# A change to a kernel

A Trainium2 kernel in Tile for eight cores. Each change is traced through the code before it is run; then its result is given, and at the end why.

## The inputs

From the reference program:

~~~python
kernel_name = 'mk_decoder_postln_d1_seqx_r8_4e3a69'
~~~

The reference program's inputs, by name, type and shape, before any split over the cores:

~~~text
x: bfloat16 [64, 128, 128]
ctx_768: bfloat16 [64, 77, 96]
L0_attn_Wq: bfloat16 [128, 128]
L0_attn_bq: bfloat16 [128]
L0_attn_Wk: bfloat16 [128, 128]
L0_attn_bk: bfloat16 [128]
L0_attn_Wv: bfloat16 [128, 128]
L0_attn_bv: bfloat16 [128]
L0_attn_Wo: bfloat16 [128, 128]
L0_attn_bo: bfloat16 [128]
L0_xattn_Wq: bfloat16 [128, 128]
L0_xattn_bq: bfloat16 [128]
L0_xattn_Wk: bfloat16 [96, 128]
L0_xattn_bk: bfloat16 [128]
L0_xattn_Wv: bfloat16 [96, 128]
L0_xattn_bv: bfloat16 [128]
L0_ffn_w_router: bfloat16 [128, 8]
L0_ffn_w_gating: bfloat16 [128, 8]
L0_ffn_w_gate: bfloat16 [8, 128, 512]
L0_ffn_w_up: bfloat16 [8, 128, 512]
L0_ffn_w_down: bfloat16 [8, 512, 128]
~~~

## The kernel

This version passes the check below. Lines that stand in the diff are not repeated here, as marked.

~~~python
from concourse import mybir
import concourse.bass as bass
from concourse.masks import make_identity
BF = mybir.dt.bfloat16
F32 = mybir.dt.float32
ALU = mybir.AluOpType
ACT = mybir.ActivationFunctionType
AX = mybir.AxisListType
ALLC = ("core_a", "core_b", "hbm")
def input_shard_spec():
    return {"x": (ALLC, None, None), "ctx_768": (ALLC, None, None)}
def kernel(tc, ins, outs):
# ... lines 13 to 23 stand in the diff
        tc.sbuf_pool(name="hbuf", bufs=4) as hp,
# ... lines 25 to 45 stand in the diff
        bvx_bc = cp.tile([128, 128], BF, name="bvx_bc")
        nc.sync.dma_start(out=bvx_bc[:], in_=ins["L0_xattn_bv"][:].partition_broadcast(128))
        wr = cp.tile([128, 16], BF, name="wr")
        nc.sync.dma_start(out=wr[:, 0:8], in_=ins["L0_ffn_w_router"][:, :])
        nc.sync.dma_start(out=wr[:, 8:16], in_=ins["L0_ffn_w_gating"][:, :])
# ... lines 51 to 287 stand in the diff
            for b in range(GB):
                T.matmul(py[:, b, :], lhsT=oT[:, b, :], rhs=woT, start=True, stop=True)
            r1 = wp.tile([128, GB, 128], F32, tag="r", name="r1")
            V.tensor_tensor(out=r1[:], in0=py[:], in1=xb[:, bs, :], op=ALU.add)
            x1 = wp.tile([128, GB, 128], BF, tag="x1", name="x1")
            layernorm(r1, x1)
            p = ps("A", [128, GB, 128], BF)
            for b in range(GB):
                T.transpose(p[:, b, :], x1[:, b, :], ident[:])
            x1T = wp.tile([128, GB, 128], BF, tag="x1T", name="x1T")
            S.copy(out=x1T[:], in_=p[:])
            x1b = wp.tile([128, GB, 128], BF, tag="x1b", name="x1b")
            G.tensor_tensor(out=x1b[:], in0=x1[:], in1=bvx_bc[:].unsqueeze(1).to_broadcast([128, GB, 128]), op=ALU.add)
            s2 = ps("A", [128, GB, 77])
# ... lines 302 to 335 stand in the diff
                T.matmul(pr[:, b].rearrange("p a e -> p (a e)"), lhsT=x2T[:, b, :], rhs=wr[:], start=True, stop=True)
            mr = wp.tile([128, GB, 2], F32, tag="mr", name="mr")
# ... lines 338 to 346 stand in the diff
            t1 = wp.tile([128, GB], F32, tag="t1", name="t1")
# ... lines 348 to 389 stand in the diff
~~~

## The check

Each version is built for the chip and then run in the instruction-level simulator with its race detector on. The run must end, and the outputs must be finite and agree with the reference within bounds. A version can fail by a data race, a semaphore race, a deadlock, NaN or inf, wrong values, a read of memory that it has not written, or a refusal by the build. The simulator fills memory that was never written with NaN and refuses most reads of bytes that still belong to an earlier tile. Tile gives a tile its slot at its first write; tiles of one tag take their slots in the order in which the code first writes them, while other ready work may be reordered; a deadlock over slots is found when the kernel is built.

## Change 1, to the kernel above

~~~diff
--- before.py
+++ after.py
@@ -13,11 +13,14 @@
     nc = tc.nc
     V, S, G, T = nc.vector, nc.scalar, nc.gpsimd, nc.tensor
     out = outs[0]
-    NB = 8
-    GB = 4
+    NB, GB, NG = 8, 2, 4
     PADT = 144
     sc1 = 8 ** -0.5
     sc2 = 128 ** -0.5
+    def after(later, earlier):
+        tc.add_manual_dep(later.ins, earlier.ins.name,
+                          mybir.DependencyInfo(mybir.DependencyClass.NoSync, mybir.DependencyReason.DATA),
+                          reason="activation table order")
     with (
         tc.sbuf_pool(name="const", bufs=1) as cp,
         tc.sbuf_pool(name="work", bufs=2) as wp,
@@ -25,21 +28,28 @@
         tc.psum_pool(name="ps", bufs=1) as pp,
         tc.tile_pool(name="dram", bufs=1, space=bass.MemoryType.DRAM) as dp,
     ):
-        def ps(tag, shape, dt=F32, bufs=3, name=None):
-            return pp.tile(shape, dt, tag=tag, bufs=bufs, name=name or tag)
+        BUFS = {"A": 3, "g": 2, "u": 2, "acc": 1}
+        def ps(tag, shape, dt=F32):
+            return pp.tile(shape, dt, tag=tag, bufs=BUFS[tag], name=tag)
         x_sb = cp.tile([128, NB, 128], BF, name="x_sb")
-        nc.sync.dma_start(out=x_sb[:], in_=ins["x"][:].rearrange("b t d -> t b d"))
+        xv = ins["x"][:].rearrange("b t d -> t b d")
+        nc.sync.dma_start(out=x_sb[:, 0:4], in_=xv[:, 0:4])
         wnat = cp.tile([128, 5, 128], BF, name="wnat")
-        for i, n in enumerate(["L0_attn_Wq", "L0_attn_Wk", "L0_attn_Wv", "L0_attn_Wo", "L0_xattn_Wq"]):
-            nc.scalar.dma_start(out=wnat[:, i, :], in_=ins[n][:, :])
+        nc.scalar.dma_start(out=wnat[:, 2, :], in_=ins["L0_attn_Wv"][:, :])
+        nc.sync.dma_start(out=x_sb[:, 4:8], in_=xv[:, 4:8])
+        nc.scalar.dma_start(out=wnat[:, 1, :], in_=ins["L0_attn_Wk"][:, :])
+        nc.sync.dma_start(out=wnat[:, 0, :], in_=ins["L0_attn_Wq"][:, :])
+        cols = cp.tile([128, 3], BF, name="cols")
+        nc.scalar.dma_start(out=cols[:, 0:1], in_=ins["L0_attn_bq"][:].unsqueeze(1))
         ctx_sb = cp.tile([77, NB, 96], BF, name="ctx_sb")
+        nc.sync.dma_start(out=wnat[:, 3, :], in_=ins["L0_attn_Wo"][:, :])
+        nc.sync.dma_start(out=wnat[:, 4, :], in_=ins["L0_xattn_Wq"][:, :])
         nc.sync.dma_start(out=ctx_sb[:], in_=ins["ctx_768"][:].rearrange("b t d -> t b d"))
         wkx = cp.tile([96, 128], BF, name="wkx")
         nc.sync.dma_start(out=wkx[:], in_=ins["L0_xattn_Wk"][:, :])
         wvx = cp.tile([96, 128], BF, name="wvx")
         nc.sync.dma_start(out=wvx[:], in_=ins["L0_xattn_Wv"][:, :])
-        cols = cp.tile([128, 3], BF, name="cols")
-        for i, n in enumerate(["L0_attn_bq", "L0_attn_bv", "L0_xattn_bq"]):
+        for i, n in ((1, "L0_attn_bv"), (2, "L0_xattn_bq")):
             nc.sync.dma_start(out=cols[:, i:i + 1], in_=ins[n][:].unsqueeze(1))
         bo_bc = cp.tile([128, 128], BF, name="bo_bc")
         nc.sync.dma_start(out=bo_bc[:], in_=ins["L0_attn_bo"][:].partition_broadcast(128))
@@ -51,237 +61,239 @@
         wg = cp.tile([128, 8, 512], BF, name="wg")
         wu = cp.tile([128, 8, 512], BF, name="wu")
         wd = cp.tile([128, 8, 4, 128], BF, name="wd")
-        nc.sync.dma_start(out=wg[:], in_=ins["L0_ffn_w_gate"][:].rearrange("e h f -> h e f"))
-        nc.sync.dma_start(out=wu[:], in_=ins["L0_ffn_w_up"][:].rearrange("e h f -> h e f"))
-        nc.sync.dma_start(out=wd[:], in_=ins["L0_ffn_w_down"][:].rearrange("e (c p) h -> p e c h", p=128))
         ident = cp.tile([128, 128], BF, name="ident")
         make_identity(nc, ident[:])
+        perm = cp.tile([128, 3, 3, 16], BF, name="perm")
+        V.memset(perm[:, 2], 0.0)
+        V.tensor_copy(out=perm[:, 0:2], in_=ident[:, 0:96].rearrange("p (c i d) -> p c d i", c=2, d=3))
+        V.tensor_copy(out=perm[:, 2, :, 0:10], in_=ident[:, 96:126].rearrange("p (i d) -> p d i", d=3))
+        V.tensor_copy(out=perm[:, 2, 0:2, 10], in_=ident[:, 126:128])
+        vl = cp.tile([128, 16, 17, 9], BF, name="vl")
+        vb = cp.tile([128, 2, 8, 8, 17 * 9 + 1], BF, name="vb")
+        G.memset(vl[:, :, :, 8:9], 1.0)
         maskh = cp.tile([128, 16], F32, name="maskh")
         G.memset(maskh[:], 1.0)
         G.affine_select(out=maskh[:], in_=maskh[:], compare_op=ALU.is_ge, fill=0.0, base=0,
                         pattern=[[-8, 16]], channel_multiplier=1)
         G.affine_select(out=maskh[:], in_=maskh[:], compare_op=ALU.is_ge, fill=0.0, base=7,
                         pattern=[[8, 16]], channel_multiplier=-1)
-        nhalf = cp.tile([128, 4], F32, name="nhalf")
+        nhalf = cp.tile([128, GB], F32, name="nhalf")
         G.memset(nhalf[:], -0.5)
-        xT = cp.tile([128, NB, 128], BF, name="xT")
-        xA = cp.tile([128, NB, 3, 3, 16], BF, name="xA")
-        V.memset(xA[:, :, 2, :, :], 0.0)
+        G.memset(vb[:].rearrange("p a b c f -> p (a b c f)").bitcast(F32), 0.0)
         QeL = cp.tile([128, NB, 4, 2, 16], BF, name="QeL")
         QoL = cp.tile([128, NB, 4, 2, 16], BF, name="QoL")
         QeA = cp.tile([128, 36, 2, 16], BF, name="QeA")
         QoA = cp.tile([128, 36, 2, 16], BF, name="QoA")
-        for q in (QeL, QoL, QeA, QoA):
-            G.memset(q[:], 0.0)
+        V.memset(QeL[:, :, :, 1, :], 0.0)
+        V.memset(QoL[:, :, :, 0, :], 0.0)
+        V.memset(QeA[:, :, 1, :], 0.0)
+        V.memset(QoA[:, :, 0, :], 0.0)
         Kbd = cp.tile([128, 16, NB, PADT], BF, name="Kbd")
         for b in range(NB):
             G.memset(Kbd[:, :, b, 128:PADT], 0.0)
-        vbl = cp.tile([128, 2, 8, 8, 72], BF, name="vbl")
-        vba = cp.tile([128, 2, 8, 8, 82], BF, name="vba")
-        G.memset(vbl[:].bitcast(F32), 0.0)
-        G.memset(vba[:].bitcast(F32), 0.0)
-        PTe = cp.tile([128, 9, 2, 4, 2, 16], BF, name="PTe")
-        PTo = cp.tile([128, 9, 2, 4, 2, 16], BF, name="PTo")
-        V.memset(PTe[:].bitcast(F32), 0.0)
-        V.memset(PTo[:].bitcast(F32), 0.0)
+        NS = 6
+        PTe = cp.tile([128, NS, 2, 4, 2, 16], BF, name="PTe")
+        PTo = cp.tile([128, NS, 2, 4, 2, 16], BF, name="PTo")
+        G.memset(PTe[:, :, :, :, 1, :], 0.0)
+        G.memset(PTo[:, :, :, :, 0, :], 0.0)
+        xT = cp.tile([128, NB, 128], BF, name="xT")
+        xA = cp.tile([128, NB * PADT], BF, name="xA")
         wT = cp.tile([128, 5, 128], BF, name="wT")
-        for i in range(5):
-            p = ps("A", [128, 128], BF)
-            T.transpose(p[:], wnat[:, i, :], ident[:])
-            V.tensor_copy(out=wT[:, i, :], in_=p[:])
         wqT, wkT, wvT, woT, wqxT = [wT[:, i, :] for i in range(5)]
-        for g in range(2):
-            p = ps("A", [128, GB, 128], BF)
-            for b in range(GB):
-                T.transpose(p[:, b, :], x_sb[:, g * GB + b, :], ident[:])
-            bs = slice(g * GB, (g + 1) * GB)
-            V.tensor_copy(out=xT[:, bs, :], in_=p[:])
-            for c in range(2):
-                S.copy(out=xA[:, bs, c], in_=xT[:, bs, 48 * c:48 * c + 48].rearrange("p b (i d) -> p b d i", d=3))
-            S.copy(out=xA[:, bs, 2, :, 0:10], in_=xT[:, bs, 96:126].rearrange("p b (i d) -> p b d i", d=3))
-            S.copy(out=xA[:, bs, 2, 0:2, 10], in_=xT[:, bs, 126:128])
+        pf = perm[:].rearrange("p c d i -> p (c d i)")
+        def xtrans(g4):
+            p = ps("A", [128, 4, 128], BF)
+            for b in range(4):
+                T.transpose(p[:, b, :], x_sb[:, 4 * g4 + b, :], ident[:])
+            V.tensor_copy(out=xT[:, 4 * g4:4 * g4 + 4, :], in_=p[:])
+            for b0 in (4 * g4, 4 * g4 + 2):
+                p = ps("u", [128, 2, PADT])
+                for b in range(2):
+                    T.matmul(p[:, b, :], lhsT=x_sb[:, b0 + b, :], rhs=pf, start=True, stop=True)
+                S.copy(out=xA[:, b0 * PADT:(b0 + 2) * PADT], in_=p[:].rearrange("p b t -> p (b t)"))
+        def wtrans(lst):
+            p = ps("A", [128, len(lst), 128], BF)
+            for j, i in enumerate(lst):
+                T.transpose(p[:, j, :], wnat[:, i, :], ident[:])
+            V.tensor_copy(out=wT[:, lst[0]:lst[-1] + 1, :], in_=p[:])
+        xtrans(0)
+        wtrans([1, 2])
+        SL = {}
+        for b in range(8):
+            SL[("L", b)] = b if b < 4 else 8 + b - 4
+        for t in range(9):
+            SL[("A", t)] = 4 + t if t < 4 else 12 + t - 4
+        def vproj(q):
+            lst = [("L", 4 * q + i) for i in range(4)]
+            pv = ps("A", [128, 4, 128])
+            for j, (_, b) in enumerate(lst):
+                T.matmul(pv[:, j, :], lhsT=xT[:, b, :], rhs=wvT, start=True, stop=True)
+            s0 = SL[lst[0]]
+            S.copy(out=vl[:, :, s0:s0 + 4, 0:8], in_=pv[:].rearrange("p t (h d) -> p h t d", h=16))
+            for t0, t1 in (((0, 4),) if q == 0 else ((4, 8), (8, 9))):
+                pv = ps("u", [128, 4, 128])
+                for t in range(t0, t1):
+                    T.matmul(pv[:, t - t0, :], lhsT=xA[:, 128 * t:128 * t + 128], rhs=wvT, start=True, stop=True)
+                s0 = SL[("A", t0)]
+                S.copy(out=vl[:, :, s0:s0 + t1 - t0, 0:8],
+                       in_=pv[:, 0:t1 - t0].rearrange("p t (h d) -> p h t d", h=16))
+            s0, s1 = (0, 8) if q == 0 else (8, 17)
+            f = slice(9 * s0, 9 * s1)
+            dv = dp.tile([8, 16, 16, 9 * (s1 - s0)], BF, name=f"dv{q}")
+            nc.sync.dma_start(out=dv[:].rearrange("c k h f -> (c k) h f"),
+                              in_=vl[:].rearrange("p h s d -> p h (s d)")[:, :, f])
+            for h in range(16):
+                hf, h8 = divmod(h, 8)
+                eng = nc.sync if h % 2 == 0 else nc.gpsimd
+                eng.dma_start(out=vb[16 * h8:16 * h8 + 16, hf, h8, :, f],
+                              in_=dv[:, :, h, :].rearrange("c k f -> k c f"))
+        def kproj(q):
+            bs = slice(4 * q, 4 * q + 4)
+            pk = ps("A", [128, 4, 128])
+            T.matmul(pk[:], lhsT=wkT, rhs=xT[:, bs, :], start=True, stop=True)
+            ksb = wp.tile([128, 4, 128], BF, tag="ksb", name="ksb")
+            V.tensor_copy(out=ksb[:], in_=pk[:])
+            for h in range(16):
+                if h % 3 == 2:
+                    S.activation(out=Kbd[:, h, bs, 0:128], in_=ksb[:], func=ACT.Copy, scale=maskh[:, h:h + 1])
+                else:
+                    V.tensor_scalar(out=Kbd[:, h, bs, 0:128], in0=ksb[:], scalar1=maskh[:, h:h + 1],
+                                    scalar2=None, op0=ALU.mult)
+        def qproj(q):
+            bs = slice(4 * q, 4 * q + 4)
+            pq = ps("A", [128, 4, 4, 2, 16])
+            T.matmul(pq[:], lhsT=wqT, rhs=xT[:, bs, :], start=True, stop=True)
+            V.tensor_scalar(out=QeL[:, bs, :, 0, :], in0=pq[:, :, :, 0, :], scalar1=cols[:, 0:1], scalar2=None, op0=ALU.add)
+            S.activation(out=QoL[:, bs, :, 1, :], in_=pq[:, :, :, 1, :], func=ACT.Identity, bias=cols[:, 0:1])
+            for hh in range(2):
+                m0 = q * 18 + hh * 9
+                pq = ps("u", [128, 9, 2, 16])
+                T.matmul(pq[:], lhsT=wqT, rhs=xA[:, m0 * 32:m0 * 32 + 288], start=True, stop=True)
+                V.tensor_scalar(out=QeA[:, m0:m0 + 9, 0, :], in0=pq[:, :, 0, :], scalar1=cols[:, 0:1], scalar2=None, op0=ALU.add)
+                S.activation(out=QoA[:, m0:m0 + 9, 1, :], in_=pq[:, :, 1, :], func=ACT.Identity, bias=cols[:, 0:1])
+        vproj(0)
+        wtrans([0])
+        kproj(0)
+        qproj(0)
+        xtrans(1)
+        wtrans([3, 4])
         bv2 = cp.tile([128, 128], BF, name="bv2")
         V.tensor_scalar(out=bv2[:], in0=cols[:, 1:2].to_broadcast([128, 128]), scalar1=2.0, scalar2=None, op0=ALU.mult)
         pb = ps("A", [128, 128])
         T.matmul(pb[:], lhsT=bv2[:], rhs=woT, start=True, stop=True)
-        bof = cp.tile([128, 128], F32, name="bof")
+        bof = cp.tile([128, 128], BF, name="bof")
         V.tensor_tensor(out=bof[:], in0=pb[:], in1=bo_bc[:], op=ALU.add)
         xb = cp.tile([128, NB, 128], BF, name="xb")
-        V.tensor_tensor(out=xb[:], in0=x_sb[:], in1=bof[:].unsqueeze(1).to_broadcast([128, NB, 128]), op=ALU.add)
-        xAf = xA[:].rearrange("p b c d i -> p (b c d i)")
-        vl = cp.tile([128, 16, 8, 9], BF, name="vl")
-        va = cp.tile([128, 16, 9, 9], BF, name="va")
-        G.memset(vl[:], 1.0)
-        G.memset(va[:], 1.0)
-        for g in range(2):
-            bs = slice(g * GB, (g + 1) * GB)
-            pv = ps("A", [128, GB, 128])
-            for b in range(GB):
-                T.matmul(pv[:, b, :], lhsT=xT[:, g * GB + b, :], rhs=wvT, start=True, stop=True)
-            S.copy(out=vl[:, :, bs, 0:8], in_=pv[:].rearrange("p b (h d) -> p h b d", h=16))
-        for t0, t1 in ((0, 4), (4, 8), (8, 9)):
-            pv = ps("A", [128, 4, 128])
-            for t in range(t0, t1):
-                T.matmul(pv[:, t - t0, :], lhsT=xAf[:, 128 * t:128 * t + 128], rhs=wvT, start=True, stop=True)
-            S.copy(out=va[:, :, t0:t1, 0:8], in_=pv[:, 0:t1 - t0].rearrange("p t (h d) -> p h t d", h=16))
-        dvl = dp.tile([8, 16, 16, 72], BF, name="dvl")
-        dva = dp.tile([8, 16, 16, 81], BF, name="dva")
-        nc.gpsimd.dma_start(out=dvl[:].rearrange("c k h f -> (c k) h f"), in_=vl[:].rearrange("p h b d -> p h (b d)"))
-        nc.gpsimd.dma_start(out=dva[:].rearrange("c k h f -> (c k) h f"), in_=va[:].rearrange("p h t d -> p h (t d)"))
-        for h in range(16):
-            hf, h8 = divmod(h, 8)
-            eng = nc.sync if h % 2 == 0 else nc.gpsimd
-            eng.dma_start(out=vbl[16 * h8:16 * h8 + 16, hf, h8, :, :], in_=dvl[:, :, h, :].rearrange("c k f -> k c f"))
-            eng.dma_start(out=vba[16 * h8:16 * h8 + 16, hf, h8, :, 0:81], in_=dva[:, :, h, :].rearrange("c k f -> k c f"))
-        for g in range(2):
-            bs = slice(g * GB, (g + 1) * GB)
-            pq = ps("A", [128, GB, 4, 2, 16])
-            T.matmul(pq[:], lhsT=wqT, rhs=xT[:, bs, :], start=True, stop=True)
-            for par, Q in ((0, QeL), (1, QoL)):
-                V.tensor_scalar(out=Q[:, bs, :, par, :], in0=pq[:, :, :, par, :],
-                                scalar1=cols[:, 0:1], scalar2=None, op0=ALU.add)
-            for hh in range(2):
-                m0 = g * 18 + hh * 9
-                pq = ps("A", [128, 9, 2, 16])
-                T.matmul(pq[:], lhsT=wqT, rhs=xAf[:, m0 * 32:m0 * 32 + 288], start=True, stop=True)
-                for par, Q in ((0, QeA), (1, QoA)):
-                    V.tensor_scalar(out=Q[:, m0:m0 + 9, par, :], in0=pq[:, :, par, :],
-                                    scalar1=cols[:, 0:1], scalar2=None, op0=ALU.add)
-            pk = ps("A", [128, GB, 128])
-            T.matmul(pk[:], lhsT=wkT, rhs=xT[:, bs, :], start=True, stop=True)
-            ksb = wp.tile([128, GB, 128], BF, tag="ksb", name="ksb")
-            S.copy(out=ksb[:], in_=pk[:])
-            for h in range(16):
-                V.tensor_scalar(out=Kbd[:, h, bs, 0:128], in0=ksb[:], scalar1=maskh[:, h:h + 1],
-                                scalar2=None, op0=ALU.mult)
+        G.tensor_tensor(out=xb[:], in0=x_sb[:], in1=bof[:].unsqueeze(1).to_broadcast([128, NB, 128]), op=ALU.add)
+        osb = cp.tile([128, 17, 16, 8], BF, name="osb")
+        exps = []
+        def chunk(kind, t, j):
+            if kind == "L":
+                return t, slice(16 * j, 16 * j + 16)
+            b, a = divmod(8 * t + j, 9)
+            c, d = divmod(a, 3)
+            return b, slice(48 * c + d, 48 * c + d + 46, 3)
+        slot_ctr = [0]
+        def unit(tl):
+            n = len(tl)
+            sp = ps("g", [128, 2, 16, 16])
+            for j, (kind, t) in enumerate(tl):
+                for cg in range(4):
+                    o = sp[32 * cg:32 * cg + 32, j, :, :]
+                    for par in range(2):
+                        b0, ts = chunk(kind, t, 2 * cg + par)
+                        q = (QeL, QoL)[par][:, t, cg] if kind == "L" else (QeA, QoA)[par][:, 4 * t + cg]
+                        T.matmul(o, lhsT=q.rearrange("p a i -> p (a i)"), rhs=Kbd[:, :, b0, ts],
+                                 start=j == 0 and par == 0, stop=True, skip_group_check=True)
+            mx = wp.tile([128, 2, 16], BF, tag="mx", name="mx")
+            with nc.allow_low_precision(reason="row max rounded to bf16"):
+                V.tensor_reduce(out=mx[:, 0:n], in_=sp[:, 0:n], axis=AX.X, op=ALU.max, negate=True)
+            T.matmul(sp[:, 0:n], lhsT=ident[:], rhs=mx[:, 0:n].unsqueeze(3).to_broadcast([128, n, 16, 16]),
+                     start=False, stop=True, skip_group_check=True)
+            pe = wp.tile([128, 2, 16, 16], BF, tag="pe", name="pe")
+            exps.append(S.activation(out=pe[:, 0:n], in_=sp[:, 0:n], func=ACT.Exp, scale=sc1))
+            pt = ps("u", [128, 2, 2, 4, 2, 16], BF)
+            for j in range(n):
+                for hf in range(2):
+                    T.transpose(pt[:, j, hf].rearrange("p c a i -> p (c a i)"),
+                                pe[:, j, 8 * hf:8 * hf + 8, :].rearrange("p h k -> p (h k)"), ident[:])
+            s0 = slot_ctr[0]
+            slot_ctr[0] = (s0 + 2) % NS
+            S.copy(out=PTe[:, s0:s0 + n, :, :, 0, :], in_=pt[:, 0:n, :, :, 0, :])
+            V.tensor_copy(out=PTo[:, s0:s0 + n, :, :, 1, :], in_=pt[:, 0:n, :, :, 1, :])
+            po = ps("A", [128, 2, 16, 9])
+            for j, (kind, t) in enumerate(tl):
+                v0 = SL[(kind, t)] * 9
+                for hf in range(2):
+                    for cg in range(4):
+                        o = po[32 * cg:32 * cg + 32, j, 8 * hf:8 * hf + 8, :]
+                        for par in range(2):
+                            T.matmul(o, lhsT=(PTe, PTo)[par][:, s0 + j, hf, cg].rearrange("p a i -> p (a i)"),
+                                     rhs=vb[:, hf, :, 2 * cg + par, v0:v0 + 9], start=par == 0, stop=par == 1)
+            rc = wp.tile([128, 2, 16], F32, tag="rc", name="rc")
+            V.reciprocal(out=rc[:, 0:n], in_=po[:, 0:n, :, 8])
+            for j, (kind, t) in enumerate(tl):
+                o0 = t if kind == "L" else 8 + t
+                if n == 2 and j == 0:
+                    V.tensor_tensor(out=osb[:, o0:o0 + 2], in0=po[:, :, :, 0:8],
+                                    in1=rc[:].unsqueeze(3).to_broadcast([128, 2, 16, 8]), op=ALU.mult)
+                elif n == 1:
+                    V.tensor_tensor(out=osb[:, o0], in0=po[:, 0, :, 0:8],
+                                    in1=rc[:, 0].unsqueeze(2).to_broadcast([128, 16, 8]), op=ALU.mult)
         ctxT = cp.tile([96, NB, 77], BF, name="ctxT")
         kxT = cp.tile([128, NB, 77], BF, name="kxT")
         Mx = cp.tile([128, NB, 77], BF, name="Mx")
-        vx = cp.tile([77, NB, 128], BF, name="vx")
+        vx = cp.tile([77, NB, 129], BF, name="vx")
+        G.memset(vx[:, :, 128:129], 1.0)
         bqx = cp.tile([128, 128], BF, name="bqx")
-        V.tensor_copy(out=bqx[:], in_=cols[:, 2:3].to_broadcast([128, 128]))
-        for g in range(2):
-            bs = slice(g * GB, (g + 1) * GB)
-            p = ps("A", [96, GB, 128], BF)
-            for b in range(GB):
-                T.transpose(p[:, b, 0:77], ctx_sb[:, g * GB + b, :], ident[0:77, 0:77])
-            V.tensor_copy(out=ctxT[:, bs, :], in_=p[:, :, 0:77])
-            p2 = ps("A", [128, GB, 77])
+        def xpre(q):
+            bs = slice(4 * q, 4 * q + 4)
+            p = ps("A", [96, 4, 128], BF)
+            for b in range(4):
+                T.transpose(p[:, b, 0:77], ctx_sb[:, 4 * q + b, :], ident[0:77, 0:77])
+            S.copy(out=ctxT[:, bs, :], in_=p[:, :, 0:77])
+            p2 = ps("A", [128, 4, 77])
             T.matmul(p2[:], lhsT=wkx[:], rhs=ctxT[:, bs, :], start=True, stop=True)
             S.copy(out=kxT[:, bs, :], in_=p2[:])
-            p3 = ps("A", [128, GB, 77])
+            p3 = ps("A", [128, 4, 77])
             T.matmul(p3[:], lhsT=wqxT, rhs=kxT[:, bs, :], start=True, stop=True)
             S.copy(out=Mx[:, bs, :], in_=p3[:])
-            p4 = ps("A", [77, GB, 128])
-            for b in range(GB):
-                T.matmul(p4[:, b, :], lhsT=ctxT[:, g * GB + b, :], rhs=wvx[:], start=True, stop=True)
-            S.copy(out=vx[:, bs, :], in_=p4[:])
-        def layernorm(r, dst):
-            st = wp.tile([128, GB, 6], F32, tag="st", name="st")
-            mv = wp.tile([128, GB, 2], F32, tag="mv", name="mv")
+            p4 = ps("A", [77, 4, 128])
+            for b in range(4):
+                T.matmul(p4[:, b, :], lhsT=ctxT[:, 4 * q + b, :], rhs=wvx[:], start=True, stop=True)
+            S.copy(out=vx[:, bs, 0:128], in_=p4[:])
+        def layernorm(r, dst, tg=""):
+            st = wp.tile([128, GB, 6], F32, tag=tg + "st", name="st")
+            mv = wp.tile([128, GB, 2], F32, tag=tg + "mv", name="mv")
             for b in range(GB):
                 V.bn_stats(out=st[:, b, :], in_=r[:, b, :])
             for b in range(GB):
                 V.bn_aggr(out=mv[:, b, :], in_=st[:, b, :])
-            ve = wp.tile([128, GB], F32, tag="ve", name="ve")
+            ve = wp.tile([128, GB], F32, tag=tg + "ve", name="ve")
             V.tensor_scalar(out=ve[:], in0=mv[:, :, 1], scalar1=1e-5, scalar2=None, op0=ALU.add)
-            rs = wp.tile([128, GB], F32, tag="rs", name="rs")
+            rs = wp.tile([128, GB], F32, tag=tg + "rs", name="rs")
             G.tensor_tensor(out=rs[:], in0=ve[:], in1=nhalf[:], op=ALU.pow)
             for b in range(GB):
                 V.tensor_scalar(out=dst[:, b, :], in0=r[:, b, :], scalar1=mv[:, b, 0:1], scalar2=rs[:, b:b + 1],
                                 op0=ALU.subtract, op1=ALU.mult)
-        every = [cp.tile([128, 8, GB, 128], BF, name=f"every{g}") for g in range(1)] * 2
-        xout = cp.tile([128, NB, 128], BF, name="xout")
-        for g in range(2):
+        x2s, x2Ts, xes, ex = {}, {}, {}, {}
+        def chain(g):
             bs = slice(g * GB, (g + 1) * GB)
-            tiles = []
-            for bl in range(GB):
-                tiles.append(("L", g * GB + bl, 0, 128))
-            for t in range(9):
-                lo, hi = max(8 * t, 36 * g), min(8 * t + 8, 36 * g + 36)
-                if lo < hi:
-                    tiles.append(("A", t, 16 * (lo - 8 * t), 16 * (hi - 8 * t)))
-            def chunk(kind, t, j):
-                if kind == "L":
-                    return t, slice(16 * j, 16 * j + 16)
-                b, a = divmod(8 * t + j, 9)
-                c, d = divmod(a, 3)
-                return b, slice(48 * c + d, 48 * c + d + 46, 3)
-            osb = wp.tile([128, 9, 16, 8], BF, tag="osb", name="osb", bufs=1)
-            units = [tiles[0:2], tiles[2:4]]
-            rest = tiles[4:]
-            full = [x for x in rest if x[3] - x[2] == 128]
-            part = [x for x in rest if x[3] - x[2] < 128]
-            units += [full[0:2], full[2:4], part]
-            slot = 0
-            slots = {}
-            for tl in units:
-                n_t = len(tl)
-                R = slice(tl[0][2], tl[0][3])
-                rows = R.stop - R.start
-                C = slice(R.start // 32, R.stop // 32)
-                sp = ps("A", [128, 2, 16, 16])
-                for j, (kind, t, r0, r1) in enumerate(tl):
-                    for cg in range(C.start, C.stop):
-                        o = sp[32 * cg:32 * cg + 32, j, :, :]
-                        for par in range(2):
-                            b0, ts = chunk(kind, t, 2 * cg + par)
-                            if kind == "L":
-                                q = (QeL, QoL)[par][:, t, cg]
-                            else:
-                                q = (QeA, QoA)[par][:, 4 * t + cg]
-                            T.matmul(o, lhsT=q.rearrange("p a i -> p (a i)"), rhs=Kbd[:, :, b0, ts],
-                                     start=par == 0, stop=par == 1)
-                mx = wp.tile([128, 2, 16], F32, tag="mx", name="mx")
-                V.tensor_reduce(out=mx[R, 0:n_t], in_=sp[R, 0:n_t], axis=AX.X, op=ALU.max)
-                sm = wp.tile([128, 2, 16, 16], BF, tag="sm", name="sm")
-                V.tensor_tensor(out=sm[R, 0:n_t], in0=sp[R, 0:n_t],
-                                in1=mx[R, 0:n_t].unsqueeze(3).to_broadcast([rows, n_t, 16, 16]), op=ALU.subtract)
-                pe = wp.tile([128, 2, 16, 16], BF, tag="pe", name="pe")
-                S.activation(out=pe[R, 0:n_t], in_=sm[R, 0:n_t], func=ACT.Exp, scale=sc1)
-                pt = ps("A", [128, 2, 2, 4, 2, 16], BF)
-                for j in range(n_t):
-                    for hf in range(2):
-                        T.transpose(pt[:, j, hf, C].rearrange("p c a i -> p (c a i)"),
-                                    pe[R, j, 8 * hf:8 * hf + 8, :].rearrange("p h k -> p (h k)"), ident[R, R])
-                for j in range(n_t):
-                    gs = slot + j
-                    S.copy(out=PTe[:, gs, :, C, 0, :], in_=pt[:, j, :, C, 0, :])
-                    V.tensor_copy(out=PTo[:, gs, :, C, 1, :], in_=pt[:, j, :, C, 1, :])
-                op_ = ps("A", [128, 2, 16, 9])
-                for j, (kind, t, r0, r1) in enumerate(tl):
-                    gs = slot + j
-                    for hf in range(2):
-                        for cg in range(C.start, C.stop):
-                            o = op_[32 * cg:32 * cg + 32, j, 8 * hf:8 * hf + 8, :]
-                            for par in range(2):
-                                vb = vbl if kind == "L" else vba
-                                T.matmul(o, lhsT=(PTe, PTo)[par][:, gs, hf, cg].rearrange("p a i -> p (a i)"),
-                                         rhs=vb[:, hf, :, 2 * cg + par, t * 9:t * 9 + 9],
-                                         start=par == 0, stop=par == 1)
-                rc = wp.tile([128, 2, 16], F32, tag="rc", name="rc")
-                V.reciprocal(out=rc[R, 0:n_t], in_=op_[R, 0:n_t, :, 8])
-                V.tensor_tensor(out=osb[R, slot:slot + n_t], in0=op_[R, 0:n_t, :, 0:8],
-                                in1=rc[R, 0:n_t].unsqueeze(3).to_broadcast([rows, n_t, 16, 8]), op=ALU.mult)
-                for j in range(n_t):
-                    slots[tl[j][:2]] = slot + j
-                slot += n_t
             po = ps("A", [128, GB, 128])
             first = True
             for bl in range(GB):
-                T.matmul(po[:, bl, :], lhsT=osb[:, slots[("L", g * GB + bl)]].rearrange("p h d -> p (h d)"),
+                T.matmul(po[:, bl, :], lhsT=osb[:, g * GB + bl].rearrange("p h d -> p (h d)"),
                          rhs=ident[:], start=first, stop=True, skip_group_check=True)
                 first = False
-            for n in range(36 * g, 36 * g + 36):
+            for n in range(18 * g, 18 * g + 18):
                 b, a = divmod(n, 9)
                 c, d = divmod(a, 3)
                 t, j = divmod(n, 8)
                 nq = 16 if c < 2 else (11 if d < 2 else 10)
                 st = 48 * c + d
-                kind, _, r0, r1 = [x for x in tiles if x[:2] == ("A", t)][0]
                 T.matmul(po[:, b - g * GB, st:st + 3 * (nq - 1) + 1:3],
-                         lhsT=osb[r0:r1, slots[("A", t)]].rearrange("p h d -> p (h d)"),
-                         rhs=ident[r0:r1, 16 * j:16 * j + nq], start=False, stop=True, skip_group_check=True)
+                         lhsT=osb[:, 8 + t].rearrange("p h d -> p (h d)"),
+                         rhs=ident[:, 16 * j:16 * j + nq], start=False, stop=True, skip_group_check=True)
             oT = wp.tile([128, GB, 128], BF, tag="oT", name="oT")
             S.copy(out=oT[:], in_=po[:])
             py = ps("A", [128, GB, 128])
@@ -302,34 +314,34 @@
             T.matmul(s2[:], lhsT=bqx[:], rhs=kxT[:, bs, :], start=True, stop=False, skip_group_check=True)
             for b in range(GB):
                 T.matmul(s2[:, b, :], lhsT=x1T[:, b, :], rhs=Mx[:, g * GB + b, :], start=False, stop=True, skip_group_check=True)
-            m2 = wp.tile([128, GB], F32, tag="m2", name="m2")
-            V.tensor_reduce(out=m2[:], in_=s2[:], axis=AX.X, op=ALU.max)
-            s2m = wp.tile([128, GB, 77], F32, tag="s2m", name="s2m")
-            V.tensor_tensor(out=s2m[:], in0=s2[:], in1=m2[:].unsqueeze(2).to_broadcast([128, GB, 77]), op=ALU.subtract)
+            m2 = wp.tile([128, GB], BF, tag="m2", name="m2")
+            with nc.allow_low_precision(reason="row max rounded to bf16"):
+                V.tensor_reduce(out=m2[:], in_=s2[:], axis=AX.X, op=ALU.max, negate=True)
+            T.matmul(s2[:], lhsT=ident[:], rhs=m2[:].unsqueeze(2).to_broadcast([128, GB, 77]),
+                     start=False, stop=True, skip_group_check=True)
+            yield
             p2e = wp.tile([128, GB, 77], BF, tag="p2e", name="p2e")
-            S.activation(out=p2e[:], in_=s2m[:], func=ACT.Exp, scale=sc2)
-            su2 = wp.tile([128, GB], F32, tag="su2", name="su2")
-            V.tensor_reduce(out=su2[:], in_=p2e[:], axis=AX.X, op=ALU.add)
-            rc2 = wp.tile([128, GB], F32, tag="rc2", name="rc2")
-            V.reciprocal(out=rc2[:], in_=su2[:])
+            e1 = S.activation(out=p2e[:], in_=s2[:], func=ACT.Exp, scale=sc2)
             p = ps("A", [77, GB, 128], BF)
             for b in range(GB):
                 T.transpose(p[:, b, :], p2e[:, b, :], ident[:])
             p2T = wp.tile([77, GB, 128], BF, tag="p2T", name="p2T")
             S.copy(out=p2T[:], in_=p[:])
-            po2 = ps("A", [128, GB, 128])
+            po2 = ps("A", [128, GB, 129])
             for b in range(GB):
                 T.matmul(po2[:, b, :], lhsT=p2T[:, b, :], rhs=vx[:, g * GB + b, :], start=True, stop=True)
+            rc2 = wp.tile([128, GB], F32, tag="rc2", name="rc2")
+            V.reciprocal(out=rc2[:], in_=po2[:, :, 128])
             r2 = wp.tile([128, GB, 128], F32, tag="r", name="r2")
             for b in range(GB):
-                V.scalar_tensor_tensor(out=r2[:, b, :], in0=po2[:, b, :], scalar=rc2[:, b:b + 1], in1=x1b[:, b, :],
+                V.scalar_tensor_tensor(out=r2[:, b, :], in0=po2[:, b, 0:128], scalar=rc2[:, b:b + 1], in1=x1b[:, b, :],
                                        op0=ALU.mult, op1=ALU.add)
-            x2 = wp.tile([128, GB, 128], BF, tag="x2", name="x2")
+            x2 = wp.tile([128, GB, 128], BF, tag="x2", name="x2", bufs=4)
             layernorm(r2, x2)
             p = ps("A", [128, GB, 128], BF)
             for b in range(GB):
                 T.transpose(p[:, b, :], x2[:, b, :], ident[:])
-            x2T = wp.tile([128, GB, 128], BF, tag="x2T", name="x2T")
+            x2T = wp.tile([128, GB, 128], BF, tag="x2T", name="x2T", bufs=4)
             S.copy(out=x2T[:], in_=p[:])
             pr = ps("A", [128, GB, 2, 8])
             for b in range(GB):
@@ -338,9 +350,10 @@
             V.tensor_reduce(out=mr[:], in_=pr[:], axis=AX.X, op=ALU.max)
             lr = wp.tile([128, GB, 2, 8], F32, tag="lr", name="lr")
             V.tensor_tensor(out=lr[:], in0=pr[:], in1=mr[:].unsqueeze(3).to_broadcast([128, GB, 2, 8]), op=ALU.subtract)
+            yield
             er = wp.tile([128, 3, GB, 8], F32, tag="er", name="er")
             S.activation(out=er[:, 0], in_=lr[:, :, 0, :], func=ACT.Exp)
-            S.activation(out=er[:, 1], in_=lr[:, :, 1, :], func=ACT.Exp, scale=10.0)
+            e2 = S.activation(out=er[:, 1], in_=lr[:, :, 1, :], func=ACT.Exp, scale=10.0)
             V.tensor_tensor(out=er[:, 2], in0=er[:, 0], in1=er[:, 1], op=ALU.mult)
             sr = wp.tile([128, 3, GB], F32, tag="sr", name="sr")
             V.tensor_reduce(out=sr[:], in_=er[:], axis=AX.X, op=ALU.add)
@@ -348,42 +361,108 @@
             V.tensor_tensor(out=t1[:], in0=sr[:, 0], in1=sr[:, 1], op=ALU.mult)
             V.scalar_tensor_tensor(out=t1[:], in0=t1[:], scalar=1e-9, in1=sr[:, 2], op0=ALU.mult, op1=ALU.add)
             V.reciprocal(out=t1[:], in_=t1[:])
-            cw = wp.tile([128, GB, 8], F32, tag="cw", name="cw")
-            V.tensor_tensor(out=cw[:], in0=er[:, 2], in1=t1[:].unsqueeze(2).to_broadcast([128, GB, 8]), op=ALU.mult)
-            xe = wp.tile([128, 8, GB, 128], BF, tag="xe", name="xe", bufs=1)
-            for b in range(GB):
-                dg = wp.tile([128, 8, 128], BF, tag="dg", name="dg")
-                for e in range(8):
-                    V.tensor_scalar(out=dg[:, e, :], in0=ident[:], scalar1=cw[:, b, e:e + 1], scalar2=None, op0=ALU.mult)
-                for e4 in range(2):
-                    p = ps("A", [128, 4, 128])
-                    T.matmul(p[:], lhsT=x2[:, b, :], rhs=dg[:, 4 * e4:4 * e4 + 4, :], start=True, stop=True)
-                    S.copy(out=xe[:, 4 * e4:4 * e4 + 4, b, :], in_=p[:])
-            acc = ps("acc", [128, GB, 128], bufs=1)
+            cw = wp.tile([128, 8, GB], BF, tag="cw", name="cw")
+            V.tensor_tensor(out=cw[:].rearrange("p e b -> p b e"), in0=er[:, 2],
+                            in1=t1[:].unsqueeze(2).to_broadcast([128, GB, 8]), op=ALU.mult)
+            pc = ps("A", [16, 128], BF)
+            T.transpose(pc[:], cw[:].rearrange("p e b -> p (e b)"), ident[:])
+            cwT = wp.tile([16, 128], BF, tag="cwT", name="cwT")
+            V.tensor_copy(out=cwT[:], in_=pc[:])
+            dcw = dp.tile([16, 128], BF, name=f"dcw{g}")
+            nc.sync.dma_start(out=dcw[:], in_=cwT[:])
+            cwb = wp.tile([128, 8, GB * 128], BF, tag="cwb", name="cwb", bufs=1)
+            nc.sync.dma_start(out=cwb[:].rearrange("p e t -> p (e t)"),
+                              in_=dcw[:].rearrange("r t -> (r t)").partition_broadcast(128))
+            xe = wp.tile([128, 8, GB * 128], BF, tag="xe", name="xe", bufs=3)
+            x2f = x2T[:].rearrange("p b t -> p (b t)")
+            for e in range(8):
+                eng = V if e < 3 else G
+                eng.tensor_tensor(out=xe[:, e, :], in0=x2f, in1=cwb[:, e, :], op=ALU.mult)
+            x2s[g], x2Ts[g], xes[g] = x2, x2f, xe
+            ex[g] = (e1, e2)
+        xout = cp.tile([128, NB, 128], BF, name="xout")
+        every = [cp.tile([128, 8, GB, 128], BF, name=f"every{g}") for g in range(2)]
+        silus = []
+        def ffn(g):
+            acc = ps("acc", [128, GB, 128])
             first = True
+            x2f, xe, x2 = x2Ts[g], xes[g], x2s[g]
             for e in range(8):
-                for c in range(4):
-                    fs = slice(128 * c, 128 * c + 128)
-                    pg = ps("g", [128, 512], bufs=2)
-                    T.matmul(pg[:], lhsT=wg[:, e, fs], rhs=x2T[:], start=True, stop=True)
-                    pu = ps("u", [128, 512], bufs=2)
-                    T.matmul(pu[:], lhsT=wu[:, e, fs], rhs=xe[:, e], start=True, stop=True)
-                    sg = hp.tile([128, 512], BF, tag="sg", name="sg")
-                    S.activation(out=sg[:], in_=pg[:], func=ACT.Silu)
-                    hT = hp.tile([128, GB, 128], BF, tag="hT", name="hT")
-                    V.tensor_tensor(out=hT[:].rearrange("p b t -> p (b t)"), in0=pu[:], in1=sg[:], op=ALU.mult)
-                    for b in range(GB):
-                        T.matmul(acc[:, b, :], lhsT=hT[:, b, :], rhs=wd[:, e, c, :], start=first, stop=True,
-                                 skip_group_check=True)
-                        first = False
-            r3 = wp.tile([128, GB, 128], F32, tag="r", name="r3")
+                for c2 in range(2):
+                    pg = ps("g", [128, 2, 256])
+                    pu = ps("u", [128, 2, 256])
+                    for k in range(2):
+                        fs = slice(128 * (2 * c2 + k), 128 * (2 * c2 + k) + 128)
+                        T.matmul(pg[:, k, :], lhsT=wg[:, e, fs], rhs=x2f, start=True, stop=True)
+                    for k in range(2):
+                        fs = slice(128 * (2 * c2 + k), 128 * (2 * c2 + k) + 128)
+                        T.matmul(pu[:, k, :], lhsT=wu[:, e, fs], rhs=xe[:, e, :], start=True, stop=True)
+                    sg = hp.tile([128, 2, 256], BF, tag="sg", name="sg")
+                    silus.append(S.activation(out=sg[:], in_=pg[:], func=ACT.Silu))
+                    hT = hp.tile([128, 2, GB, 128], BF, tag="hT", name="hT")
+                    V.tensor_tensor(out=hT[:].rearrange("p k b t -> p (k b t)"), in0=pu[:].rearrange("p k t -> p (k t)"),
+                                    in1=sg[:].rearrange("p k t -> p (k t)"), op=ALU.mult)
+                    for k in range(2):
+                        for b in range(GB):
+                            T.matmul(acc[:, b, :], lhsT=hT[:, k, b, :], rhs=wd[:, e, 2 * c2 + k, :], start=first,
+                                     stop=True, skip_group_check=True)
+                            first = False
+                    yield
+            bs = slice(g * GB, (g + 1) * GB)
+            r3 = wp.tile([128, GB, 128], F32, tag="r3", name="r3")
             V.tensor_tensor(out=r3[:], in0=acc[:], in1=x2[:], op=ALU.add)
-            layernorm(r3, xout[:, bs, :])
-            with tc.collective(replica_groups=[list(range(8))], shared_outs=[every[g][:]], sems=1) as cc:
+            layernorm(r3, xout[:, bs, :], "f")
+            ev = every[g % 2]
+            with tc.collective(replica_groups=[list(range(8))], shared_outs=[ev[:]], sems=1) as cc:
                 (recv,) = cc.sems
                 cc.remote_dma_broadcast_einops(
-                    every[g][:].rearrange("p r b d -> p r (b d)"), xout[:, bs, :].rearrange("p b d -> p (b d)"),
+                    ev[:].rearrange("p r b d -> p r (b d)"), xout[:, bs, :].rearrange("p b d -> p (b d)"),
                     remote_sem=recv, repeat="R p f -> S p R f")
-                cc.wait_inc(recv, 16, acquire=[every[g][:]])
+                cc.wait_inc(recv, 16, acquire=[ev[:]])
             for r in range(8):
-                nc.sync.dma_start(out=out[r * 8 + g * GB:r * 8 + g * GB + GB].rearrange("b t d -> t b d"), in_=every[g][:, r])
+                nc.sync.dma_start(out=out[r * 8 + g * GB:r * 8 + g * GB + GB].rearrange("b t d -> t b d"), in_=ev[:, r])
+        def run(gen):
+            for _ in gen:
+                pass
+        def adv(gen):
+            next(gen)
+        unit([("L", 0), ("L", 1)])
+        unit([("A", 0), ("A", 1)])
+        unit([("A", 2)])
+        V.tensor_copy(out=bqx[:], in_=cols[:, 2:3].to_broadcast([128, 128]))
+        xpre(0)
+        run(chain(0))
+        vproj(1)
+        kproj(1)
+        qproj(1)
+        for e in range(0, 8, 2):
+            nc.sync.dma_start(out=wg[:, e:e + 2], in_=ins["L0_ffn_w_gate"][e:e + 2].rearrange("e h f -> h e f"))
+            nc.sync.dma_start(out=wu[:, e:e + 2], in_=ins["L0_ffn_w_up"][e:e + 2].rearrange("e h f -> h e f"))
+            nc.sync.dma_start(out=wd[:, e:e + 2], in_=ins["L0_ffn_w_down"][e:e + 2].rearrange("e (c p) h -> p e c h", p=128))
+        unit([("L", 2), ("L", 3)])
+        unit([("A", 3), ("A", 4)])
+        xpre(1)
+        run(chain(1))
+        for k in (2, 3):
+            unit([("L", 2 * k), ("L", 2 * k + 1)])
+            unit([("A", 2 * k + 1), ("A", 2 * k + 2)])
+        c2, c3 = chain(2), chain(3)
+        f0 = ffn(0)
+        adv(c2), adv(c3)
+        k1, k2 = 4, 11
+        for _ in range(k1 + 1):
+            adv(f0)
+        adv(c2), adv(c3)
+        for _ in range(k2 - k1):
+            adv(f0)
+        run(c2), run(c3)
+        run(f0)
+        for g in range(1, NG):
+            run(ffn(g))
+        for e in [ex[0][1], ex[1][1]] + exps:
+            after(silus[0], e)
+        for e1, e2 in (ex[2], ex[3]):
+            after(e1, silus[k1])
+            after(silus[k1 + 1], e1)
+            after(e2, silus[k2])
+            after(silus[k2 + 1], e2)
~~~

### Trace

1. Hunks in order.
   - Constants: `NB, GB, NG = 8, 2, 4`, and a helper `after` that records NoSync edges.
   - PSUM: `BUFS` gives A 3, g 2, u 2, acc 1.
   - Loads: x is split in two, and the weights and `cols` are spread over the sync and scalar queues.
   - Constants in SBUF: `perm` is new, `va` is merged into `vl` and `vbl`/`vba` into `vb`, the memsets of the Q tiles and of PTe/PTo cover halves only, and PTe/PTo become a 6-slot ring.
   - `xtrans`, `wtrans`, `vproj`, `kproj`, `qproj`: xA is made by matmul, with slot map `SL`.
   - `unit`: the max is subtracted by a matmul; `osb` covers all tiles.
   - `chain` becomes a generator, with a ones column in `vx` and routing weights through DRAM `dcw`.
   - `ffn` becomes a generator, with two `every` buffers and four collectives.
   - The tail interleaves everything and adds manual edges.

2. PSUM space. 3+2+2+1 = 8 banks, exactly the eight of the Trainium skill's "PSUM" page. Largest tiles: `sp` is 2·16·16·4 = 2048 B, `pg` is 2·256·4 = 2048 B, `po2` is 2·129·4 = 1032 B and `xtrans` "u" is 2·144·4 = 1152 B. Each fits one bank.

3. SBUF space. The const pool is near 156,000 B (vb 39,424, Kbd 36,864, wg/wu/wd 24,576, every 8,192, the rest smaller). Work is near 37,400 B (xe 3·4096, cwb 4096) and hbuf 8,192 B. That is about 201,600 B against about 208 KiB, a margin above 10 KiB.

4. Does `perm` rebuild xA? Output column (c,d,i) must take token 48c+3i+d. `ident[:, 0:96]` viewed as (c i d) gives that for c=0,1. For c=2, `ident[:, 96:126]` fills i 0..9 and `ident[:, 126:128]` fills i=10 for d=0,1; the rest is zeroed first by `V.memset(perm[:, 2], 0.0)`. The matmul with lhsT x_sb[t,d] yields 144 columns per batch, the old layout.

5. Are bytes of `vl` and `vb` written before use? SL maps L0..3 to 0..3, A0..3 to 4..7, L4..7 to 8..11 and A4..8 to 12..16. vproj(0) fills slots 0..7 and moves columns 0:72; vproj(1) fills 8..11, 12..15 and 16, then moves 72:153. A3 reads xA columns 384:512, inside the 576 of xtrans(0). A4 needs batch 4 and runs in vproj(1), after xtrans(1). The ones column comes from `G.memset(vl[:, :, :, 8:9], 1.0)`. Off-diagonal vb zeros come from a memset of 19,712 bf16 = 9,856 fp32, a whole number. Slot by slot, the coverage is complete.

6. Q and PT halves. QeL parity 1 is memset and parity 0 written; QoL is the reverse, and A likewise. qproj(0) covers m 0..17 and qproj(1) 18..35. Unit A3 reads m 12..15; A4 reads 16..19, after qproj(1). PTe memsets index 1 while copies fill index 0; PTo is opposite. Ring starts are 0, 2, 4, 0, and a reuse waits on the earlier matmul reads through the tracked tile.

7. `start=j == 0 and par == 0` in `sp`. In quadrant cg, j=0 par=0 clears the bank's bits there and writes; par=1 adds. For j=1 par=0 the bits of those columns are clear, so it overwrites, and par=1 adds. Quadrants are independent. The ident matmul with start=False then finds every bit of 0:n set and adds the negated maximum. The "PSUM" page states this add-or-overwrite rule and allows a synchronised read inside a group; the reduction is ordered by its data. Rounding the maximum to bf16 cancels, because the ones column sums the same exponentials.

8. Unit `po`: par 0 starts, par 1 adds, and each start clears only finished groups. For n=1, reads stop at 0:1. Full-row A tiles use rows whose padding Q is the bias, so they stay finite. Chain coverage: chain(0) uses n 0..17, t 0..2; chain(1) t 2..4; chain(2) t 4..6; chain(3) t 6..8. The units issued before each provide exactly these.

9. Chain. In `s2`, bqx starts over both batches, then two adds, then the max add: right. `vx[:, :, 128:129]` is memset to 1, so `po2[:, :, 128]` is the sum. `bqx` is written before `run(chain(0))`. `cw` [p, e, b] transposes to row 2e+b, and `dcw` flattened is (e b t), matching cwb [e, 256] and x2T (b t). xe multiplies SBUF operands on V and G, legal for both.

10. Can the manual edges close a cycle? silus[0] follows nine unit exps and e1/e2 work of chains 0 and 1, none of which needs a silu. f0 advances 5 times (silus 0..4), then 7 more (5..11), matching k1=4 and k2=11; 16 yields exist. e1 of c2 and c3 follow silus[4], and silus[5] follows both. Question: does tag A stall? s2(c2) may hold one of three slots while c3 writes po, py, p, s2. If p(c3) must take that slot, it waits for e1(c2), which waits for silus[4]; ffn uses only g, u, acc, so silus[4] arrives. Then s2(c3), e1(c3) and silus[5] follow. No cycle.

11. xe has `bufs=3` for four groups, and xe(3) is written in code before the last four steps of f0, which still read xe(0). Does it lock? xe(3) waits for steps 12..15. Those need silus[12], after e2 of c2 and c3; both e2 precede xe in their chains and need no xe slot. The remaining f0 steps are ready work on other tags, so they may pass the waiting write. xe(0) is then released. cwb with one buffer: cwb(3) waits for xe(2), which has the third slot. x2 and x2T have four each. The wait is real but finite.

12. FFN. `pg` k=1 start clears bits after k=0 is finished; `acc` starts once, and b=1 overwrites clear bits. fs = 128·(2·c2+k) matches wd chunk 2·c2+k. acc(1) waits for r3 of group 0.

13. Collectives. every[0] serves groups 0 and 2, every[1] groups 1 and 3. Reuse while a peer still stores group 0 out is the question; the same `shared_outs` and `acquire` protocol already guards a single buffer used twice, and each new buffer is used twice as well. The output rows r·8+2g..+2 tile all 64.

14. New operand forms: Identity with a bf16 `cols` bias and Copy with an fp32 `maskh` scale. The Trainium skill's "ScalarE activation tables" page allows bias and scale as per-partition SBUF pointers; it does not give a dtype limit. `negate=True` on the reduction is consistent with the following add. The bf16 output is wrapped in `allow_low_precision`.

15. Weighing. No certain fault stands. The riskiest access is the first write of xe(3) over xe(0), ordered by f0's last `rhs=xe[:, e, :]` reads, which need nothing from c3 beyond e2. The remaining doubt lies in the builder's acceptance of the new operands and the slot schedule. The forecast is that it passes.

Verdict before the run: it passes the check (chance of passing: 75 in 100).

### Result

The version passed the check.

## Why change 1 passed

A near version deadlocked:

~~~text
concourse.bass_interp.DeadlockException: Deadlock detected!
Tile g_1634 (needed by I-1636, InstMatmult from kernel.py::393) is waiting for a slot of tag 'g' (without tag= or offset=, a tile's tag is its name) of pool 'ps' (bufs=2); all of that tag's slots are held by g_1606, g_1620.
Tile u_1635 (needed by I-1638, InstMatmult from kernel.py::396) is waiting for a slot of tag 'u' (without tag= or offset=, a tile's tag is its name) of pool 'ps' (bufs=2); all of that tag's slots are held by u_1607, u_1621.
If the tiles on a line above must be live at the same time, raise bufs= for their tag or give some of them another tag.
[cut]
~~~

From that version to this one (the hunks that bear on the fault; 6 others are left out):

~~~diff
--- before.py
+++ after.py
@@ -319,4 +320,5 @@
             T.matmul(s2[:], lhsT=ident[:], rhs=m2[:].unsqueeze(2).to_broadcast([128, GB, 77]),
                      start=False, stop=True, skip_group_check=True)
+            yield
             p2e = wp.tile([128, GB, 77], BF, tag="p2e", name="p2e")
             e1 = S.activation(out=p2e[:], in_=s2[:], func=ACT.Exp, scale=sc2)
@@ -349,4 +351,5 @@
             lr = wp.tile([128, GB, 2, 8], F32, tag="lr", name="lr")
             V.tensor_tensor(out=lr[:], in0=pr[:], in1=mr[:].unsqueeze(3).to_broadcast([128, GB, 2, 8]), op=ALU.subtract)
+            yield
             er = wp.tile([128, 3, GB, 8], F32, tag="er", name="er")
             S.activation(out=er[:, 0], in_=lr[:, :, 0, :], func=ACT.Exp)
@@ -377,5 +380,5 @@
                 eng.tensor_tensor(out=xe[:, e, :], in0=x2f, in1=cwb[:, e, :], op=ALU.mult)
             x2s[g], x2Ts[g], xes[g] = x2, x2f, xe
-            return e1, e2
+            ex[g] = (e1, e2)
         xout = cp.tile([128, NB, 128], BF, name="xout")
         every = [cp.tile([128, 8, GB, 128], BF, name=f"every{g}") for g in range(2)]
@@ -405,8 +408,9 @@
                                      stop=True, skip_group_check=True)
                             first = False
+                    yield
             bs = slice(g * GB, (g + 1) * GB)
-            r3 = wp.tile([128, GB, 128], F32, tag="r", name="r3")
+            r3 = wp.tile([128, GB, 128], F32, tag="r3", name="r3")
             V.tensor_tensor(out=r3[:], in0=acc[:], in1=x2[:], op=ALU.add)
-            layernorm(r3, xout[:, bs, :])
+            layernorm(r3, xout[:, bs, :], "f")
             ev = every[g % 2]
             with tc.collective(replica_groups=[list(range(8))], shared_outs=[ev[:]], sems=1) as cc:
@@ -418,4 +422,9 @@
             for r in range(8):
                 nc.sync.dma_start(out=out[r * 8 + g * GB:r * 8 + g * GB + GB].rearrange("b t d -> t b d"), in_=ev[:, r])
+        def run(gen):
+            for _ in gen:
+                pass
+        def adv(gen):
+            next(gen)
         unit([("L", 0), ("L", 1)])
         unit([("A", 0), ("A", 1)])
@@ -434,15 +443,24 @@
         unit([("A", 3), ("A", 4)])
         xpre(1)
-        ea.append(chain(1))
+        run(chain(1))
         for k in (2, 3):
             unit([("L", 2 * k), ("L", 2 * k + 1)])
             unit([("A", 2 * k + 1), ("A", 2 * k + 2)])
-        eb = [chain(2), chain(3)]
-        for g in range(NG):
-            ffn(g)
-        for e in [x[1] for x in ea] + exps:
+        c2, c3 = chain(2), chain(3)
+        f0 = ffn(0)
+        adv(c2), adv(c3)
+        k1, k2 = 4, 11
+        for _ in range(k1 + 1):
+            adv(f0)
+        adv(c2), adv(c3)
+        for _ in range(k2 - k1):
+            adv(f0)
+        run(c2), run(c3)
+        run(f0)
+        for g in range(1, NG):
+            run(ffn(g))
+        for e in [ex[0][1], ex[1][1]] + exps:
             after(silus[0], e)
-        k1, k2 = 9, 25
-        for e1, e2 in eb:
+        for e1, e2 in (ex[2], ex[3]):
             after(e1, silus[k1])
             after(silus[k1 + 1], e1)
~~~

The easiest place to break it was the pair of gates on chains 2 and 3: `after(e1, silus[k1])` with `after(silus[k1 + 1], e1)`, and the same for e2. Tiles of tag A must be first written in code order; that rule is the stated slot rule.

The near version wrote chain(2) whole, then chain(3), then every `ffn`, with `k1, k2 = 9, 25`. All of chain(3)'s A tiles, its `s2` included, therefore stood behind chain(2)'s `pc`, which depends on e2 of chain(2). That e2 waits for silus[25], which lies behind silus[10]. silus[10] waits for e1 of chain(3), which needs that `s2`: a cycle.

Its message fits: two g and two u tiles are held and the next step finds none. A g tile stays held until its silu has read it, and the first silu that the cycle stops is silus[10], so these are the tiles of steps 10 and 11. The printed part of the message names neither a silu nor an exp; the cycle is read from the code.

Here the two `yield` lines in `chain` and `adv(c2), adv(c3)` write both `s2` tiles before silus[5], and both `pr` tiles before e2 of either chain. Five advances of `f0` give silus 0..4 and seven more give 5..11, so `k1, k2 = 4, 11` agree with the code order. Of PSUM, `ffn` takes only g, u and acc, so its steps up to silus[4] and silus[11] take no A slot of their own.

The trace in hindsight. The forecast was right. Step 10 decided it: it matched the advance counts to k1 and k2, and followed `s2` and the e1 gate through tag A. It left the second gate, e2 with `pr`, untraced through tag A; the same interleaving clears it. Step 15 ranked the xe(3) reuse as the riskiest access, whereas the near version broke at the gates.

Step 2's list of largest tiles leaves out `pk` of tag A and `pu` of tag u, which are 2048 B each and still fit one bank.

Step 13 rested on the passing code's use of one buffer twice and did not trace the cross-core order. Step 11 relied on later `ffn` steps passing the waiting xe(3) write. The pass settles both for the simulator, along with the builder's acceptance of the operands in step 14; the chip was not run.

To carry over. When manual order edges interleave two streams that share a pool tag, list the first writes of that tag in code order and check that no tile needed before a gate stands behind a tile that only follows a later gate.
